# A change to a kernel

A Trainium2 kernel in raw Bass. Each change is traced through the code before it is run; then its result is given, and at the end why.

## The inputs

The reference program's inputs, by name, type and shape:

~~~text
x: float32 [8, 256, 512]
ctx_2048: float32 [8, 256, 512]
L0_xattn_ssm_kernel: float32 [32, 512]
L0_xattn_D: float32 [32]
L0_ffn_gate_w: float32 [16, 512]
L0_ffn_w_gate: float32 [16, 512, 352]
L0_ffn_w_up: float32 [16, 512, 352]
L0_ffn_w_down: float32 [16, 352, 512]
L0_ffn_sw_gate: float32 [512, 704]
L0_ffn_sw_up: float32 [512, 704]
L0_ffn_sw_down: float32 [704, 512]
~~~

## The kernel

This version passes the check below. Parts that the changes do not touch are left out, as marked.

~~~python
import concourse.bass as bass
from concourse import mybir
from contextlib import ExitStack
fp32 = mybir.dt.float32
fp32r = mybir.dt.float32r
bf16 = mybir.dt.bfloat16
int32 = mybir.dt.int32
ALU = mybir.AluOpType
ACT = mybir.ActivationFunctionType
AX = mybir.AxisListType
P = 128
PASSES = ((0, 0), (0, 1), (1, 0))
def wait(eng, sem, value):
    if not (isinstance(value, int) and value <= 0):
        eng.wait_ge(sem, value)
def xattn_moe_kernel(nc, x, ctx, taps, skip, gate_w, w_gate, w_up, w_down, sw_gate, sw_up, sw_down, out):
    B, ROWS, L = x.shape
    H = taps.shape[0]
    HD = ROWS // H
    E, _, I = w_gate.shape
    IS = sw_gate.shape[1]
    CAP, TOPK, EPS = 256, 4, 1e-5
    T = B * ROWS
    LB = L // P
    GH = 4
    GR = GH * HD
    NG = H // GH
    TR = P // B
    TT = GR // TR
# ... lines 30 to 34 left out
    SJ = -(-IS // P)
    SK = [min(P, IS - j * P) for j in range(SJ)]
    ORDER = [SJ - 1] + list(range(SJ - 1))
    REST = SK[-1]
    UP = IS + E
# ... lines 40 to 42 left out
    NT = NG * TT
# ... lines 44 to 55 left out
    with es:
        def sem(name):
            return es.enter_context(nc.semaphore(name))
# ... lines 59 to 100 left out
        sw = place("sw", [P, LB, 2, UP + IS], fp32r)
        sd = place("sd", [P, SJ, 2, L], fp32r)
# ... lines 103 to 106 left out
        midh = place("midh", [P, SJ, CAP], fp32r)
        midl = place("midl", [P, SJ, CAP], fp32r)
        ffn_end = cursor[0]
        cursor[0] = stage_at
        sw_raw = place("sw_raw", [P, 2, 2 * IS], fp32)
        cursor[0] = ffn_end
        yo = place("yo", [P, TT, L], fp32)
        x1 = place("x1", [P, 2, TT, L], fp32)
# ... lines 115 to 169 left out
        slot_b = place("slot_b", [P, HALVES], fp32)
        idx_g = [place(f"idx_g{k}", [P, HALVES], int32) for k in range(2)]
        idx_s = [place(f"idx_s{k}", [P, HALVES], int32) for k in range(2)]
        wts_g = [place(f"wts_g{k}", [P, HALVES], fp32) for k in range(2)]
        wts_s = [place(f"wts_s{k}", [P, HALVES], fp32) for k in range(2)]
        cursor[0] = shared_at
        raw_w = [raw_w0, place("raw_w1", [P, LB, 2 * I], fp32)]
        raw_d = [raw_d0, place("raw_d1", [P, EJ, L], fp32)]
        ew = [ew0, place("ew1", [P, LB, 2, 2 * I], fp32r)]
# ... lines 179 to 184 stand in the diff
        egu = [gu[:, 0, :], gu[:, 1, :], yb[:, 3, :]]
        taps_in, taps_out = sem("taps_in"), sem("taps_out")
        gate_in = sem("gate_in")
        swraw_in = [sem("swraw_in0"), sem("swraw_in1")]
        sd_in = sem("sd_in")
        ctx_in, x_in = sem("ctx_in"), sem("x_in")
        toep_in = [sem("toep_in0"), sem("toep_in1")]
        xn_out, out_out = sem("xn_out"), sem("out_out")
        raw_in = [sem("raw_in0"), sem("raw_in1")]
        rawd_in = [sem("rawd_in0"), sem("rawd_in1")]
        rows_in = [sem("rows_in0"), sem("rows_in1")]
        added = sem("added")
        consts = sem("consts")
        pad_ok, skip_ok, taps_hl = sem("pad_ok"), sem("skip_ok"), sem("taps_hl")
        gate_t, gate_h, gate_l = sem("gate_t"), sem("gate_h"), sem("gate_l")
        sw_h, sw_l = sem("sw_h"), sem("sw_l")
# ... lines 201 to 214 left out
        gu_mm, sil_ok, mid_ok, mid_h, mid_l = sem("gu_mm"), sem("sil_ok"), sem("mid_ok"), sem("mid_h"), sem("mid_l")
        rest_l = sem("rest_l")
        dn_mm, dn_ok = sem("dn_mm"), sem("dn_ok")
# ... lines 218 to 230 left out
        SW_PIECES = LB + SJ // 2
# ... lines 232 to 235 left out
        def _(sp):
# ... lines 237 to 244 left out
            def load_toep(n, k):
                h = toep_dram[n]
                src = bass.AP(h.tensor, h.offset, [[1, P], [TW, 2], [1, L]])
                sp.dma_start(toep[k][:].bitcast(fp32), src).then_inc(toep_in[k], 16)
            def load_shared(piece):
                if piece < LB:
                    rows = slice(piece * P, (piece + 1) * P)
                    sp.dma_start(sw_raw[:, piece % 2, 0:IS], sw_gate[rows, :]).then_inc(swraw_in[piece % 2], 16)
                    sp.dma_start(sw_raw[:, piece % 2, IS:2 * IS], sw_up[rows, :]).then_inc(swraw_in[piece % 2], 16)
# ... lines 254 to 262 stand in the diff
                    sp.dma_start(dst_g[g, t], src[:, t, :]).then_inc(signal, 16)
            def steps(g, heads, post, chunk, ahead):
                for hl in range(GH):
                    if heads:
                        n = GH * g + hl
                        if not (isinstance(n, int) and n + 2 >= H):
                            sp.wait_ge(conv, n + 1)
                            load_toep(n + 2, hl % 2)
                    if hl == 0 and post:
                        store(xn_g, xn, g - 1, t_nrm, xn_out, TT * (g - 1))
                    if hl == 0 and chunk:
                        store(out_g, yo, g - 2, dn_ok, out_out, TT * (g - 2))
                    if hl == 1 and ahead:
                        wait(sp, x1_ok, TT * g)
                        wait(sp, c_tr, TT * (g + 2))
                        load_group(g + 2)
# ... lines 279 to 290 left out
            load_shared(0)
            load_shared(1)
            def load_split_slot(piece, high, low):
                sp.wait_ge(sw_h, high)
                sp.wait_ge(sw_l, low)
                load_shared(piece)
            sp.wait_ge(conv, 1)
            load_toep(2, 0)
            sp.wait_ge(conv, 2)
            load_toep(3, 1)
            load_split_slot(2, 1, 1)
            sp.wait_ge(conv, 3)
            load_toep(4, 0)
            load_split_slot(3, 2, 2)
# ... lines 305 to 322 stand in the diff
            load_toep(9, 1)
            steps(2, True, True, True, True)
            with sp.Fori(3, NG - 2) as g:
                steps(g, True, True, True, True)
            steps(NG - 2, True, True, True, False)
            steps(NG - 1, True, True, True, False)
            steps(NG, False, True, True, False)
            def load_raw_w(e, k):
                sp.dma_start(raw_w[k][:, :, 0:I], wg_e[e]).then_inc(raw_in[k], 16)
# ... lines 332 to 343 left out
            sp.wait_ge(gu_mm, SJ * NG)
            load_raw_w(1, 1)
            load_raw_d(1, 1)
            store(out_g, yo, NG - 1, dn_ok, out_out, TT * (NG - 1))
# ... lines 348 to 360 left out
        def _(pe):
# ... lines 362 to 365 left out
            def convolve(n, hl):
                s = hl % 2
                pe.wait_ge(kv_h, n + 1)
                if isinstance(n, int) and n == 0:
# ... lines 370 to 372 left out
                pe.wait_ge(toep_in[s], 16 * ((n - s) // 2 + 1) if isinstance(n, int) else n * 8 + (16 - 8 * s))
                wait(pe, d_mul, n)
                for lb in range(LB):
                    steps = [(m, a, b) for m in range(lb + 1) for a, b in PASSES]
                    for i, (m, a, b) in enumerate(steps):
                        d = (LB - 1 - lb + m) * P
                        rhs = (kvh, kvl)[b]
                        last = pe.matmul(yb[:, lb, 0:PW], toep[s][:, a, d:d + P], rhs[:, s, m, :],
                                         start=(i == 0), stop=(i == len(steps) - 1))
# ... lines 382 to 405 left out
            def router_waits(g):
                pe.wait_ge(lgT_ok, g + 1)
                pe.wait_ge(n_l, TT * g + TT)
                if not isinstance(g, int) or g < NG - 1:
                    pe.wait_ge(k_ev, TT * g + TT * 2)
            def router(g):
                at = SK[-1]
                for t in range(TT):
                    last = pe.transpose(mb[:, 1, t * E:(t + 1) * E], lgT[at:at + E, t * P:(t + 1) * P],
                                        ident[at:at + E, at:at + E])
                last.then_inc(lg_tr, 1)
            def gate_up(g, i):
                j = ORDER[i]
                if isinstance(g, int) and g == 0 and i == 0:
                    pe.wait_ge(sw_h, LB)
                    pe.wait_ge(sw_l, LB - len(POOL_PIECES))
                    pe.wait_ge(sw_lp, len(POOL_PIECES))
# ... lines 423 to 429 stand in the diff
                    pe.wait_ge(lgT_ok, g + 1)
                for u in range(2):
                    m = SK[j] + (E if j == SJ - 1 and u == 0 else 0)
                    for c in range(LB):
                        for a, b in PASSES:
                            col = u * UP + j * P
                            last = pe.matmul(gu[0:m, i % 2, u * GT:(u + 1) * GT], sw[:, c, a, col:col + m],
                                             xT[:, c, b, :], start=(c == 0 and (a, b) == PASSES[0]),
# ... lines 438 to 456 stand in the diff
                    mixed_out(g - 1, g)
                if chunk:
                    down(g - 2)
                if post and chunk:
                    normalised(g - 1)
                convolve(GH * g + 1, 1)
                if post and not chunk:
                    normalised(g - 1)
                if prep:
                    prep_ctx(g + 1)
                if post:
                    gate_up(g - 1, 0)
                    gate_up(g - 1, 1)
                convolve(GH * g + 2, 2)
                if post:
                    router_waits(g - 1)
                    gate_up(g - 1, 2)
                    router(g - 1)
                    gate_up(g - 1, 3)
                if prep:
                    prep_q(g + 1)
                convolve(GH * g + 3, 3)
                if post:
                    gate_up(g - 1, 4)
                    gate_up(g - 1, 5)
# ... lines 482 to 497 left out
            steps(1, True, True, False)
            pe.wait_ge(sw_h, SW_PIECES)
            pe.wait_ge(sw_l, SW_PIECES - len(POOL_PIECES))
            steps(2, True, True, True)
            with pe.Fori(3, NG - 1) as g:
                steps(g, True, True, True)
            steps(NG - 1, False, True, True)
# ... lines 505 to 517 left out
            for i in range(3, SJ):
# ... lines 519 to 528 left out
            def rows_t(e, k):
                pe.wait_ge(rows_in[k], 16 * HALVES * ((e - k) // 2) + 16 * HALVES if isinstance(e, int)
                           else e * (8 * HALVES) + (16 - 8 * k) * HALVES)
                for h in range(HALVES):
                    wait(pe, g_l, HALVES * e - HALVES + h + 1)
                    transposes(yb[:, h, :], lambda c: xg[k][:, h, c * P:(c + 1) * P]).then_inc(g_tr, 1)
            def expert_gu(e, k, j):
                m = EK[j]
                if j == 0:
                    pe.wait_ge(ew_h, LB * e + LB)
# ... lines 539 to 544 stand in the diff
                        for a, b in PASSES:
                            col = u * I + j * P
                            last = pe.matmul(egu[j][0:m, u * CAP:(u + 1) * CAP], ew[k][:, c, a, col:col + m],
                                             xgT[k][:, c, b, :], start=(c == 0 and (a, b) == PASSES[0]),
                                             stop=(c == LB - 1 and (a, b) == PASSES[-1]))
                last.then_inc(e_mm, 1)
            def expert_down(e, k):
                pe.wait_ge(e_midh, EJ * e + EJ)
                pe.wait_ge(e_midl, EJ * e + EJ)
                pe.wait_ge(ed_h, e + 1)
                pe.wait_ge(ed_l, e + 1)
                for h in range(HALVES):
                    wait(pe, e_ok, HALVES * e - HALVES + h + 1)
                    for j in range(EJ):
                        for a, b in PASSES:
                            lhs = (midh, midl)[a]
                            last = pe.matmul(mb[:, h, :], lhs[0:EK[j], EJ * k + j, h * P:(h + 1) * P],
                                             ed[k][0:EK[j], j, b, :], start=(j == 0 and (a, b) == PASSES[0]),
                                             stop=(j == EJ - 1 and (a, b) == PASSES[-1]))
                    last.then_inc(e_dn, 1)
            def unit(e, k, before, next1, next2):
# ... lines 566 to 568 left out
                    slots(e + 2)
                if next1:
                    rows_t(e + 1, 1 - k)
                else:
                    expert_gu(e, k, 2)
                if before:
                    expert_down(e - 1, 1 - k)
                if next1:
                    expert_gu(e, k, 2)
# ... lines 578 to 586 stand in the diff
                unit(2 * i, 0, True, True, True)
                unit(2 * i + 1, 1, True, True, True)
            unit(E - 2, 0, True, True, False)
            unit(E - 1, 1, True, False, False)
            expert_down(E - 1, 1)
        @block.scalar
        def _(act):
            def split_shared(piece):
                s = piece % 2
                if piece < LB:
                    act.wait_ge(swraw_in[s], 32 * (piece // 2 + 1))
                    act.activation(sw[:, piece, 0, 0:IS], sw_raw[:, s, 0:IS], ACT.Copy)
                    act.activation(sw[:, piece, 0, UP:UP + IS], sw_raw[:, s, IS:2 * IS], ACT.Copy).then_inc(sw_h, 1)
                else:
                    act.wait_ge(sd_in, 32 * (piece - LB + 1) + (16 if piece == SW_PIECES - 1 else 0))
# ... lines 602 to 608 stand in the diff
            def norm_q(g):
                act.wait_ge(x_rs, g + 1)
                for t in range(TT):
                    wait(act, q_tr, TT * (g - 1) + t + 1)
                    norm(xq[:, t, ::-1], x_t[:, bass.ds(g % 3, 1), t, :].rearrange("p s l -> p (s l)"), t,
                         xrs, xnb, x_nrm)
            def norm_tokens(g):
                act.wait_ge(t_rs, g + 1)
                wait(act, n_tr, TT * g)
                wait(act, xn_out, 16 * TT * g)
                for t in range(TT):
                    norm(xn[:, t, :], x1[:, bass.ds(g % 2, 1), t, :].rearrange("p s l -> p (s l)"), t,
                         trs, tnb, t_nrm)
            def evacuate(dst, g, arrived, signal, free, free_at):
                for t in range(TT):
# ... lines 624 to 626 left out
                    act.activation(tile, mb[:, t, :].rearrange("p (c w) -> p c w", c=LB), ACT.Copy).then_inc(signal, 1)
            def round_kv(n, s):
                if isinstance(n, int) and n == 0:
# ... lines 630 to 633 left out
                act.activation(kvh[:, s, :, :], kv[:, s, :, :], ACT.Copy).then_inc(kv_h, 1)
            def silu(g, i):
                m = SK[ORDER[i]]
                act.wait_ge(gu_mm, SJ * g + i + 1)
                wait(act, mid_ok, SJ * g + max(i - 1, 0))
                act.activation(sil[0:m, i % 2, :], gu[0:m, i % 2, 0:GT], ACT.Silu).then_inc(sil_ok, 1)
                if i == 0:
                    wait(act, lg_tr, g)
                    act.activation(lgT[m:m + E, :], gu[m:m + E, 0, 0:GT], ACT.Copy).then_inc(lgT_ok, 1)
            def round_mid(g, i):
                j = ORDER[i]
                m = SK[j]
                act.wait_ge(mid_ok, SJ * g + i + 1)
                wait(act, dn_mm, TT * g)
                act.activation(midh[0:m, j, :], mid[0:m, i % 2, :], ACT.Copy).then_inc(mid_h, 1)
            def round_tokens(g):
                for t in range(TT):
                    act.wait_ge(n_tr, TT * g + t + 1)
                    wait(act, gu_mm, SJ * g)
                    act.activation(xT[:, :, 0, t * P:(t + 1) * P], mb[:, t, :].rearrange("p (c k) -> p c k", c=LB),
                                   ACT.Copy).then_inc(n_h, 1)
            def keep_scores(g):
                act.wait_ge(lg_tr, g + 1)
                act.activation(logits[:, bass.ds(g, 1), :].rearrange("p a e -> p (a e)"), mb[:, 1, 0:TT * E],
                               ACT.Copy).then_inc(lg_ok, 1)
# ... lines 659 to 662 left out
            def steps(g, prep, post, extra=()):
                for piece in extra[0:1]:
                    split_shared(piece)
                round_kv(GH * g + 2, 0)
                if post:
                    norm_tokens(g - 1)
                    round_tokens(g - 1)
                if not prep:
                    exponents(0)
                for piece in extra[1:2]:
                    split_shared(piece)
                round_kv(GH * g + 3, 1)
                if prep:
                    evacuate(kT, g + 1, c_tr, k_ev, kv_m, GH * g - 1)
                if post:
                    for i in range(2):
                        silu(g - 1, i)
                        round_mid(g - 1, i)
                if prep:
                    round_kv(GH * g + 4, 0)
                    norm_q(g + 1)
# ... lines 684 to 690 stand in the diff
                        round_mid(g - 1, i)
                if prep:
                    evacuate(qT, g + 1, q_tr, q_ev, d_mul, GH * g)
                    round_kv(GH * g + 5, 1)
                for piece in extra[3:4]:
                    split_shared(piece)
                if post:
                    for i in range(4, 6):
                        silu(g - 1, i)
                        round_mid(g - 1, i)
            evacuate(kT, 0, c_tr, k_ev, c_tr, 0)
            round_kv(0, 0)
            round_kv(1, 1)
            norm_q(0)
            evacuate(qT, 0, q_tr, q_ev, q_tr, 0)
            act.wait_ge(gate_t, 1)
# ... lines 707 to 713 stand in the diff
            steps(NG - 1, False, True)
            norm_tokens(NG - 1)
            round_tokens(NG - 1)
            silu(NG - 1, 0)
            keep_scores(NG - 1)
            exponents(1)
            def split_w(e, k, c):
                act.wait_ge(raw_in[k], 32 * ((e - k) // 2) + 32 if isinstance(e, int) else e * 16 + (32 - 16 * k))
                wait(act, e_mm, EJ * e - EJ)
                act.activation(ew[k][:, c, 0, :], raw_w[k][:, c, :], ACT.Copy).then_inc(ew_h, 1)
            def split_d(e, k):
                act.wait_ge(rawd_in[k], 32 * ((e - k) // 2) + 32 if isinstance(e, int) else e * 16 + (32 - 16 * k))
                wait(act, e_dn, HALVES * e - HALVES)
                act.activation(ed[k][:, 0:2, 0, :], raw_d[k][:, 0:2, :], ACT.Copy)
                act.activation(ed[k][0:EK[2], 2, 0, :], raw_d[k][0:EK[2], 2, :], ACT.Copy).then_inc(ed_h, 1)
            def weigh(e, k):
                act.wait_ge(kept, e + 1)
                for h in range(HALVES):
                    act.wait_ge(e_dn, HALVES * e + h + 1)
                    wait(act, added, 16 * HALVES * e)
                    act.activation(yo[:, h, :], mb[:, h, :], ACT.Copy, scale=wts_s[k][:, h:h + 1]).then_inc(e_ok, 1)
            def round_rows(e, k):
                for h in range(HALVES):
                    act.wait_ge(g_tr, HALVES * e + h + 1)
                    wait(act, e_mm, EJ * e - EJ)
                    act.activation(xgT[k][:, :, 0, h * P:(h + 1) * P],
                                   yb[:, h, :].rearrange("p (c n) -> p c n", c=LB), ACT.Copy).then_inc(g_h, 1)
            def e_silu(e, k, j):
                m, s = EK[j], (EJ * k + j) % 2
                act.wait_ge(e_mm, EJ * e + j + 1)
                wait(act, e_mid, EJ * e + j - 1)
                act.activation(sil[0:m, s, :], egu[j][0:m, 0:CAP], ACT.Silu).then_inc(e_sil, 1)
            def e_round(e, k, j):
                m, s = EK[j], (EJ * k + j) % 2
                act.wait_ge(e_mid, EJ * e + j + 1)
                wait(act, e_dn, HALVES * e - HALVES)
                act.activation(midh[0:m, EJ * k + j, :], mid[0:m, s, :], ACT.Copy).then_inc(e_midh, 1)
            def unit(e, k, before, next1):
# ... lines 752 to 758 stand in the diff
                e_round(e, k, 0)
                e_silu(e, k, 1)
                e_round(e, k, 1)
                if next1:
                    round_rows(e + 1, 1 - k)
                else:
                    e_silu(e, k, 2)
                    e_round(e, k, 2)
                if before:
                    weigh(e - 1, 1 - k)
                if next1:
                    e_silu(e, k, 2)
            for i in range(SJ):
                if i:
                    silu(NG - 1, i)
                round_mid(NG - 1, i)
                if i in (2, 3):
# ... lines 776 to 783 stand in the diff
            with act.Fori(1, E // 2 - 1) as i:
                unit(2 * i, 0, True, True)
                unit(2 * i + 1, 1, True, True)
            unit(E - 2, 0, True, True)
            unit(E - 1, 1, True, False)
            weigh(E - 1, 1)
        @block.gpsimd
        def _(pool):
            made = [0]
# ... lines 793 to 808 left out
            def inverse(rs, nb, ve, nm, steps, ready, count, used, signal):
                pool.wait_ge(ready, count)
                wait(pool, used, TT * (count - 1))
                pool.tensor_tensor(rs[:], ve[:], half_neg[:], ALU.pow).then_inc(steps, 1)
                pool.wait_ge(steps, count)
# ... lines 814 to 818 left out
            def pairs(n, g, hl):
# ... lines 820 to 822 left out
                if isinstance(n, int) and n == 2:
# ... lines 824 to 827 left out
                for d in range(HD):
                    w = (HD - d) * B
                    last = pool.tensor_tensor(kv[:, s, :, POFF[d]:POFF[d] + w], src[:, :, 0:w],
# ... lines 831 to 838 left out
            def low_mid(g, i):
                j = ORDER[i]
                m = SK[j]
                pool.wait_ge(mid_h, SJ * g + i + 1)
                wait(pool, dn_mm, TT * g)
                pool.tensor_tensor(midl[0:m, j, :], mid[0:m, i % 2, :], midh[0:m, j, :].bitcast(fp32), ALU.subtract)\
                    .then_inc(mid_l, 1)
            def steps(g, prep, post, chunk):
                if chunk:
                    low_mid(g - 2, 4)
                    low_mid(g - 2, 5)
                pairs(GH * g + 2, g, 2)
                if post:
                    inverse_t(g - 1)
                low_kv(GH * g + 2, 0)
                pairs(GH * g + 3, g, 3)
                low_kv(GH * g + 3, 1)
                if prep:
                    pairs(GH * g + 4, g + 1, 0)
                if post:
                    low_mid(g - 1, 1)
                if prep:
                    inverse_x(g + 1)
                    low_kv(GH * g + 4, 0)
                    pairs(GH * g + 5, g + 1, 1)
                if post:
                    low_mid(g - 1, 2)
                    low_mid(g - 1, 3)
                if prep:
                    low_kv(GH * g + 5, 1)
# ... lines 869 to 871 left out
            steps(0, True, False, False)
            for piece in POOL_PIECES:
                pool.wait_ge(sw_h, piece + 1)
                for to, at in ((0, 0), (UP, IS)):
                    last = pool.tensor_tensor(sw[:, piece, 1, to:to + IS], sw_raw[:, piece % 2, at:at + IS],
                                              sw[:, piece, 0, to:to + IS].bitcast(fp32), ALU.subtract)
                last.then_inc(sw_lp, 1)
            steps(1, True, True, False)
            steps(2, True, True, True)
            with pool.Fori(3, NG - 1) as g:
                steps(g, True, True, True)
            steps(NG - 1, False, True, True)
# ... lines 884 to 903 left out
            def scatter(e, k):
                wait(pool, added, 16 * HALVES * e)
                for h in range(HALVES):
                    if isinstance(e, int):
# ... lines 908 to 914 left out
                    pool.indirect_dma_start(out_rows, bass.IndirectOffsetOnAxis(idx_s[k][:, h:h + 1], 0),
                                            yo[:, h, :], None, bounds_check=T - 1, oob_is_err=False,
# ... lines 917 to 924 left out
            def e_low(e, k, j):
# ... lines 926 to 928 left out
                pool.tensor_tensor(midl[0:m, EJ * k + j, :], mid[0:m, s, :],
                                   midh[0:m, EJ * k + j, :].bitcast(fp32), ALU.subtract).then_inc(e_midl, 1)
            def unit(e, k, before, next2):
# ... lines 932 to 938 left out
                if isinstance(e, int) and e == E - 1:
# ... lines 940 to 942 left out
            for i in range(1, SJ):
# ... lines 944 to 958 left out
        def _(dve):
# ... lines 960 to 964 left out
            def split_shared(piece):
                s = piece % 2
                dve.wait_ge(sw_h, piece + 1)
                if piece < LB:
                    for to, at in ((0, 0), (UP, IS)):
                        last = dve.tensor_tensor(sw[:, piece, 1, to:to + IS], sw_raw[:, s, at:at + IS],
                                                 sw[:, piece, 0, to:to + IS].bitcast(fp32), ALU.subtract)
                    last.then_inc(sw_l, 1)
# ... lines 973 to 979 stand in the diff
                for t in range(TT):
                    dve.bn_stats(st[:, t, :], tile(t))
                dve.drain()
                for t in range(TT):
                    dve.bn_aggr(mv[:, t, :], st[:, t, :])
                dve.drain()
                dve.tensor_scalar(nm[:], mv[:, :, 0:1].rearrange("p t a -> p (t a)"), -1.0, None, ALU.mult)
                dve.tensor_scalar(ve[:], mv[:, :, 1:2].rearrange("p t a -> p (t a)"), EPS, None, ALU.add)\
# ... lines 988 to 990 left out
            def x1_tile(g, t):
                return x1[:, bass.ds(g % 2, 1), t, :].rearrange("p s l -> p (s l)")
# ... lines 993 to 997 left out
            def multiply(n, g, hl):
# ... lines 999 to 1003 left out
                for d in range(HD):
                    w = (HD - d) * B
                    last = dve.tensor_tensor(prod[:, s, :, d, d * B:HD * B], yb[:, :, POFF[d]:POFF[d] + w],
                                             q[:, :, 0:w], ALU.mult)
                    if d:
                        last = dve.tensor_tensor(prod[:, s, :, HD - d, 0:w], yb[:, :, POFF[d]:POFF[d] + w],
# ... lines 1010 to 1018 left out
            def add_x(g):
                for t in range(TT):
                    dve.wait_ge(o_tr, TT * g + t + 1)
                    wait(dve, dn_ok, TT * (g - 1))
# ... lines 1023 to 1027 left out
            def low_tokens(g):
                for t in range(TT):
                    dve.wait_ge(n_h, TT * g + t + 1)
                    wait(dve, gu_mm, SJ * g)
                    cols = slice(t * P, (t + 1) * P)
                    dve.tensor_tensor(xT[:, :, 1, cols], mb[:, t, :].rearrange("p (c n) -> p c n", c=LB),
                                      xT[:, :, 0, cols].bitcast(fp32), ALU.subtract).then_inc(n_l, 1)
            def middle(g, i):
                m = SK[ORDER[i]]
                dve.wait_ge(sil_ok, SJ * g + i + 1)
                wait(dve, mid_h, SJ * g + max(i - 1, 0))
                wait(dve, mid_l, (SJ - 1) * g + max(i - 2, 0))
                if i == 2:
                    dve.wait_ge(rest_l, g + 1)
                dve.tensor_tensor(mid[0:m, i % 2, :], sil[0:m, i % 2, :], gu[0:m, i % 2, GT:2 * GT], ALU.mult)\
                    .then_inc(mid_ok, 1)
            def low_rest(g):
                dve.wait_ge(mid_h, SJ * g + 1)
                wait(dve, dn_mm, TT * g)
                dve.tensor_tensor(midh[REST:2 * REST, SJ - 1, :], mid[0:REST, 0, :],
                                  midh[0:REST, SJ - 1, :].bitcast(fp32), ALU.subtract).then_inc(rest_l, 1)
            def chunk_sum(g, tiles=range(TT)):
                for t in tiles:
                    dve.wait_ge(dn_mm, TT * g + t + 1)
                    wait(dve, out_out, 16 * TT * g)
                    dve.tensor_tensor(yo[:, t, :], gu[:, t, :], x1_tile(g, t), ALU.add).then_inc(dn_ok, 1)
# ... lines 1054 to 1133 left out
            def values(first, last):
                cols = slice(first * NT, last * NT)
                for h in range(HALVES):
                    end = dve.tensor_tensor(VH[:, cols, h, :], V[:, cols, :],
                                            in_half[:, h, cols].unsqueeze(2)
                                            .broadcast_to([P, cols.stop - cols.start, 6]), ALU.mult)
                link(end)
            def steps(g, prep, post, chunk, extra=()):
                if chunk:
                    add_x(g - 1)
                if not prep:
                    start_round_one()
                multiply(GH * g, g, 0)
                if post and not chunk:
                    add_x(g - 1)
                if chunk:
                    chunk_sum(g - 2, [0])
                add_up(GH * g, g, 0)
                if chunk:
                    chunk_sum(g - 2, [1])
                if isinstance(g, int) and g == 0:
                    dve.wait_ge(gate_h, 1)
                    dve.tensor_tensor(sw[:, :, 1, IS:UP], mb[:, 0, 0:LB * E].rearrange("p (c e) -> p c e", c=LB),
                                      sw[:, :, 0, IS:UP].bitcast(fp32), ALU.subtract).then_inc(gate_l, 1)
                if post:
                    low_tokens(g - 1)
                for piece in extra[0:1]:
                    split_shared(piece)
                for hl in range(1, GH):
                    multiply(GH * g + hl, g, hl)
                    if post:
                        middle(g - 1, 2 * hl - 2)
                    add_up(GH * g + hl, g, hl)
                    if post and hl == 1:
                        low_rest(g - 1)
                    if post:
                        middle(g - 1, 2 * hl - 1)
# ... lines 1171 to 1177 stand in the diff
            dve.memset(carrier_d[:], 0.0)
            dve.wait_ge(taps_in, 32)
            dve.wait_ge(pad_ok, 1)
            link(dve.tensor_copy(pad[:, 0:L], tap_rows[:, ::-1]))
            link(dve.tensor_tensor(pad[:, L - 1:L], pad[:, L - 1:L], skip_t[:], ALU.add))
            link(dve.tensor_copy(padhl[:, 0, :], pad[:]))
            dve.tensor_tensor(padhl[:, 1, :], pad[:], padhl[:, 0, :].bitcast(fp32), ALU.subtract).then_inc(taps_hl, 1)
            dve.wait_ge(k_ev, TT)
            for d in range(HD):
                w = (HD - d) * B
                last = dve.tensor_tensor(kv[:, 0, :, POFF[d]:POFF[d] + w], kT[:, 0, :, 0:w],
# ... lines 1189 to 1191 left out
            dve.wait_ge(kv_h, 1)
            dve.tensor_tensor(kvl[:, 0, :, :], kv[:, 0, :, :], kvh[:, 0, :, :].bitcast(fp32), ALU.subtract)\
                .then_inc(kv0_l, 1)
            dve.wait_ge(consts, N_CONST)
            dve.tensor_scalar(row_i[:, 1:2], row_i[:, 0:1], B - 1, None, ALU.bitwise_and)
            link(dve.tensor_scalar(row_i[:, 2:3], row_i[:, 0:1], B.bit_length() - 1, None, ALU.logical_shift_right))
            link(dve.tensor_copy(row_f[:], row_i[:]))
            dve.tensor_scalar(later_row[:], col_i[:], row_f[:, 0:1], None, ALU.is_gt)
            dve.tensor_scalar(earlier_b[:], colmod_i[:], row_f[:, 1:2], None, ALU.is_gt)
# ... lines 1201 to 1207 stand in the diff
            steps(NG - 1, False, True, True)
            add_x(NG - 1)
            top(0)
# ... lines 1211 to 1218 stand in the diff
                    col = e * NT + t
                    last = dve.tensor_scalar(onehot[:, t, :], iota_c[:], rank_in[:, bass.ds(col, 1)], None,
                                             ALU.is_equal)
                last.then_inc(oh_ok, 1)
            def decode(e, k):
                dve.wait_ge(sl_mm, e + 1)
                wait(dve, rows_in[k], 16 * HALVES * ((e - k) // 2) if isinstance(e, int)
                     else e * (8 * HALVES) - 8 * k * HALVES)
                wait(dve, dec[2], e)
# ... lines 1228 to 1240 left out
            def keep_slots(e, k):
                wait(dve, added, 16 * HALVES * (e - 1) if isinstance(e, int) else e * (16 * HALVES) - 16 * HALVES)
# ... lines 1243 to 1251 left out
            def low_rows(e, k):
                for h in range(HALVES):
                    dve.wait_ge(g_h, HALVES * e + h + 1)
                    wait(dve, e_mm, EJ * e - EJ)
                    cols = slice(h * P, (h + 1) * P)
                    dve.tensor_tensor(xgT[k][:, :, 1, cols], yb[:, h, :].rearrange("p (c n) -> p c n", c=LB),
                                      xgT[k][:, :, 0, cols].bitcast(fp32), ALU.subtract).then_inc(g_l, 1)
# ... lines 1259 to 1265 left out
            def unit(e, k, before, next1, next2):
# ... lines 1267 to 1271 left out
                if next1:
# ... lines 1273 to 1278 left out
                if next1:
                    low_w(e + 1, 1 - k, 2)
                    low_rows(e + 1, 1 - k)
# ... lines 1282 to 1295 left out
            places()
            values(0, 2)
            middle(NG - 1, 3)
            one_hot(0)
            middle(NG - 1, 4)
            decode(0, 0)
            middle(NG - 1, 5)
            one_hot(1)
            for c in range(LB):
# ... lines 1305 to 1313 stand in the diff
                unit(2 * i, 0, True, True, True)
                unit(2 * i + 1, 1, True, True, True)
            unit(E - 2, 0, True, True, False)
            unit(E - 1, 1, True, False, False)
            dve.wait_ge(e_ok, HALVES * E)
_INS = ['x', 'ctx_2048', 'L0_xattn_ssm_kernel', 'L0_xattn_D', 'L0_ffn_gate_w', 'L0_ffn_w_gate', 'L0_ffn_w_up',
        'L0_ffn_w_down', 'L0_ffn_sw_gate', 'L0_ffn_sw_up', 'L0_ffn_sw_down']
_OUTS = [((8, 256, 512), 'float32')]
def kernel(**inputs):
# ... lines 1323 to 1339 left out
~~~

## The check

Each version is built for the chip and then run in the instruction-level simulator with its race detector on. The run must end, and the outputs must be finite and agree with the reference within bounds. A version can fail by a data race, a semaphore race, a deadlock, NaN or inf, wrong values, a read of memory that it has not written, or a refusal by the build. The simulator fills memory that was never written with NaN and refuses most reads of bytes that still belong to an earlier tile.

## Change 1, to the kernel above

~~~diff
--- before.py
+++ after.py
@@ -179,6 +179,8 @@
         assert cursor[0] <= shared_at + LB * 2 * (UP + IS) * 4
         ed = [ed0, place("ed1", [P, EJ, 2, L], fp32r)]
         xgT = [xT, place("xgT1", [P, LB, 2, CAP], fp32r)]
+        def raw_down(piece):
+            return x1[:, 1, :, :] if piece == LB + 1 else yo[:]
         yb = es.enter_context(nc.psum_tensor("yb", [P, LB, 512], fp32))
         gu = es.enter_context(nc.psum_tensor("gu", [P, 2, 512], fp32))
         mb = es.enter_context(nc.psum_tensor("mb", [P, 2, 512], fp32))
@@ -254,9 +256,9 @@
                 else:
                     for h in range(2):
                         j = 2 * (piece - LB) + h
-                        sp.dma_start(yo[0:SK[j], h, :], sw_down[j * P:j * P + SK[j], :]).then_inc(sd_in, 16)
+                        sp.dma_start(raw_down(piece)[0:SK[j], h, :], sw_down[j * P:j * P + SK[j], :]).then_inc(sd_in, 16)
                         if j == SJ - 1:
-                            sp.dma_start(yo[REST:2 * REST, h, :], sw_down[j * P:IS, :]).then_inc(sd_in, 16)
+                            sp.dma_start(raw_down(piece)[REST:2 * REST, h, :], sw_down[j * P:IS, :]).then_inc(sd_in, 16)
             def store(dst_g, src, g, done, signal, count):
                 for t in range(TT):
                     wait(sp, done, count + t + 1)
@@ -305,18 +307,18 @@
             sp.wait_ge(c_tr, TT * 2)
             load_group(2)
             load_shared(LB)
+            load_shared(LB + 1)
             sp.wait_ge(conv, 4)
             load_toep(5, 1)
             sp.wait_ge(conv, 5)
             load_toep(6, 0)
-            load_split_slot(LB + 1, LB + 1, LB - 1)
+            load_split_slot(LB + 2, LB + 1, LB - 1)
             sp.wait_ge(conv, 6)
             load_toep(7, 1)
             store(xn_g, xn, 0, t_nrm, xn_out, 0)
             sp.wait_ge(x1_ok, TT)
             sp.wait_ge(c_tr, TT * 3)
             load_group(3)
-            load_split_slot(LB + 2, LB + 2, LB)
             sp.wait_ge(conv, 7)
             load_toep(8, 0)
             sp.wait_ge(conv, 8)
@@ -423,7 +425,7 @@
                 pe.wait_ge(n_h, TT * g + TT)
                 pe.wait_ge(n_l, TT * g + TT)
                 if i < TT:
-                    wait(pe, dn_ok, TT * g)
+                    wait(pe, dn_ok, TT * (g - 1) + i + 1)
                 else:
                     wait(pe, mid_ok, SJ * g + i - 1)
                 if i == TT:
@@ -438,19 +440,24 @@
                                              stop=(c == LB - 1 and (a, b) == PASSES[-1]))
                 last.then_inc(gu_mm, 1)
             def down(g, tiles=range(TT)):
-                pe.wait_ge(mid_h, SJ * g + SJ)
-                pe.wait_ge(mid_l, (SJ - 1) * g + SJ - 1)
+                first = g == NG - 1 if isinstance(g, int) else False
+                pe.wait_ge(mid_h, SJ * g + SJ - (1 if first else 0))
+                pe.wait_ge(mid_l, (SJ - 1) * g + SJ - 1 - (1 if first else 0))
                 pe.wait_ge(rest_l, g + 1)
                 for t in tiles:
                     cols = slice(t * P, (t + 1) * P)
+                    pe.matmul(gu[:, t, :], midh[0:2 * REST, SJ - 1, cols], sd[0:2 * REST, SJ - 1, 0, :],
+                              start=True, stop=False)
+                    pe.matmul(gu[:, t, :], midh[0:REST, SJ - 1, cols], sd[0:REST, SJ - 1, 1, :],
+                              start=False, stop=False)
                     for j in range(SJ - 1):
+                        if first and t == 0 and j == SJ - 2:
+                            pe.wait_ge(mid_h, SJ * g + SJ)
+                            pe.wait_ge(mid_l, (SJ - 1) * g + SJ - 1)
                         for a, b in PASSES:
-                            pe.matmul(gu[:, t, :], (midh, midl)[a][:, j, cols], sd[:, j, b, :],
-                                      start=(j == 0 and (a, b) == PASSES[0]), stop=False)
-                    pe.matmul(gu[:, t, :], midh[0:2 * REST, SJ - 1, cols], sd[0:2 * REST, SJ - 1, 0, :],
-                              start=False, stop=False)
-                    pe.matmul(gu[:, t, :], midh[0:REST, SJ - 1, cols], sd[0:REST, SJ - 1, 1, :],
-                              start=False, stop=True).then_inc(dn_mm, 1)
+                            last = pe.matmul(gu[:, t, :], (midh, midl)[a][:, j, cols], sd[:, j, b, :],
+                                             start=False, stop=(j == SJ - 2 and (a, b) == PASSES[-1]))
+                    last.then_inc(dn_mm, 1)
             def steps(g, prep, post, chunk):
                 convolve(GH * g, 0)
                 if post:
@@ -539,6 +546,8 @@
                     pe.wait_ge(ew_l, LB * e + LB)
                     pe.wait_ge(g_h, HALVES * e + HALVES)
                     pe.wait_ge(g_l, HALVES * e + HALVES)
+                if isinstance(e, int) and e == 0 and j < TT:
+                    pe.wait_ge(dn_ok, TT * (NG - 1) + j + 1)
                 wait(pe, e_mid, EJ * e - EJ + j + 1)
                 for u in range(2):
                     for c in range(LB):
@@ -578,9 +587,8 @@
             slots(0)
             down(NG - 1, [0])
             slots(1)
+            rows_t(0, 0)
             down(NG - 1, [1])
-            rows_t(0, 0)
-            pe.wait_ge(dn_ok, TT * NG)
             unit(0, 0, False, True, True)
             unit(1, 1, True, True, True)
             with pe.Fori(1, E // 2 - 1) as i:
@@ -602,7 +610,7 @@
                     for h in range(2):
                         j = 2 * (piece - LB) + h
                         m = SK[j] if j < SJ - 1 else 2 * REST
-                        last = act.activation(sd[0:m, j, 0, :], yo[0:m, h, :], ACT.Copy)
+                        last = act.activation(sd[0:m, j, 0, :], raw_down(piece)[0:m, h, :], ACT.Copy)
                     last.then_inc(sw_h, 1)
             def norm(dst, src, t, rs, nb, signal):
                 act.activation(dst, src, ACT.Identity, bias=nb[:, t:t + 1], scale=rs[:, t:t + 1]).then_inc(signal, 1)
@@ -684,7 +692,8 @@
                 if post:
                     keep_scores(g - 1)
                 for piece in extra[2:3]:
-                    split_shared(piece)
+                    if piece:
+                        split_shared(piece)
                 if post:
                     for i in range(2, 4):
                         silu(g - 1, i)
@@ -707,7 +716,7 @@
             act.activation(sw[:, :, 0, IS:UP], mb[:, 0, 0:LB * E].rearrange("p (c e) -> p c e", c=LB), ACT.Copy)\
                 .then_inc(gate_h, 1)
             steps(0, True, False, (0, 1, 2, 3))
-            steps(1, True, True, (4, 5, 6))
+            steps(1, True, True, (4, 5, None, 6))
             steps(2, True, True)
             with act.Fori(3, NG - 1) as g:
                 steps(g, True, True)
@@ -752,7 +761,7 @@
                 if before:
                     e_round(e - 1, 1 - k, 2)
                 split_d(e, k)
-                if next1:
+                if next1 and not (isinstance(e, int) and e == 0):
                     for c in range(LB):
                         split_w(e + 1, 1 - k, c)
                 e_silu(e, k, 0)
@@ -776,8 +785,11 @@
                     split_w(0, 0, i - 2)
             split_w(0, 0, 2)
             split_w(0, 0, 3)
+            for c in range(LB):
+                split_w(1, 1, c)
+            act.wait_ge(gu_mm, SJ * NG)
+            round_rows(0, 0)
             act.wait_ge(dn_mm, TT * NG)
-            round_rows(0, 0)
             act.wait_ge(out_out, 16 * TT * NG)
             unit(0, 0, False, True)
             unit(1, 1, True, True)
@@ -973,7 +985,7 @@
                 else:
                     for h in range(2):
                         j = 2 * (piece - LB) + h
-                        last = dve.tensor_tensor(sd[0:SK[j], j, 1, :], yo[0:SK[j], h, :],
+                        last = dve.tensor_tensor(sd[0:SK[j], j, 1, :], raw_down(piece)[0:SK[j], h, :],
                                                  sd[0:SK[j], j, 0, :].bitcast(fp32), ALU.subtract)
                     last.then_inc(sw_l, 1)
             def stats(tile, st, mv, ve, nm, signal):
@@ -1171,7 +1183,8 @@
                     if prep and hl == 1:
                         prep_stats(g + 1)
                     for piece in extra[hl:hl + 1]:
-                        split_shared(piece)
+                        if piece:
+                            split_shared(piece)
                     if not prep and hl == 1:
                         softmax(0)
                         find(0)
@@ -1201,7 +1214,7 @@
             link(dve.tensor_scalar(same_b[:], colmod_i[:], row_f[:, 1:2], None, ALU.is_equal))
             link(dve.tensor_tensor(before_in_b[:], same_b[:], later_row[:], ALU.mult))
             steps(0, True, False, False, (0, 1))
-            steps(1, True, True, False, (4, 5, 6))
+            steps(1, True, True, False, (4, 5, None, 6))
             steps(2, True, True, True)
             with dve.Fori(3, NG - 1) as g:
                 steps(g, True, True, True)
@@ -1211,8 +1224,8 @@
             choose(0)
             chunk_sum(NG - 2, [0])
             weights(0)
+            low_tokens(NG - 1)
             chunk_sum(NG - 2, [1])
-            low_tokens(NG - 1)
             def one_hot(e):
                 wait(dve, sl_mm, e)
                 for t in range(NT):
@@ -1305,9 +1318,9 @@
                 low_w(0, 0, c)
             chunk_sum(NG - 1, [0])
             decode(1, 1)
+            low_rows(0, 0)
             values(2, E)
             chunk_sum(NG - 1, [1])
-            low_rows(0, 0)
             unit(0, 0, False, True, True)
             unit(1, 1, True, True, True)
             with dve.Fori(1, E // 2 - 1) as i:
~~~

### Trace

1. Hunks in order.
 - `raw_down`: raw rows of shared piece LB+1 go to `x1[:, 1]`, other down pieces stay in `yo`.
 - `load_shared`: DMA destinations change; signal stays `sd_in`.
 - SP: `load_shared(LB + 1)` directly after `load_shared(LB)`; piece LB+2 now under `load_split_slot(LB + 2, LB + 1, LB - 1)`; the old later load is gone.
 - `gate_up`: `dn_ok` wait is per bank of `gu`.
 - `down`: remainder block first, last block waited for late in the final group.
 - `expert_gu`: `dn_ok` waits for e=0; PE tail puts `rows_t(0, 0)` before `down(NG-1, [1])` and drops the full `dn_ok` wait.
 - ACT: source of the `sd` split, `if piece`, `(4, 5, None, 6)`, `split_w(1, 1, c)` and `round_rows(0, 0)` hoisted.
 - DVE: same source and extras, `low_tokens(NG-1)` and `low_rows(0, 0)` hoisted.

2. Sizes. `gate_up(..., 0..5)` gives SJ=6; L=512 gives LB=4; SW_PIECES=4+3=7. Pieces 4, 5, 6 are the down pieces. DVE takes 0 and 1 in group 0, so `POOL_PIECES` holds two pieces if it covers 2 and 3 (its line is not printed).

3. Memory for piece 5. Could `x1[:, 1]` be live? `x1_tile(g, t)` uses `g % 2`, so group 0 uses half 0. Half 1 is first written for group 1 by `add_x(1)`, at the start of DVE `steps(2)`. DVE reads piece 5 in `steps(1)` after `sw_h` 6, which follows ACT's read. Both reads precede the overwrite. Any other names placed over those bytes would lie in unprinted lines.

4. Memory for piece 6. It overwrites piece 4's bytes in `yo`. The wait is `sw_h >= 5` and `sw_l >= 3`: pieces 0 to 4 high, and 0, 1, 4 low by DVE. Both readers are finished. `chunk_sum(0)` writes `yo` in `steps(2)`, after the DVE split of piece 6. The bytes are ordered, provided each split waits for its own DMA.

5. That proviso: what does `sd_in` prove? ACT waits `32 * (piece - LB + 1) + (16 if last)`: 32 for piece 4, 64 for piece 5, 112 for piece 6. Each row block DMA adds 16: two for piece 4, two for piece 5, three for piece 6. Total 112 matches.

6. Formerly piece 5 was issued by `load_split_slot(LB + 1, LB + 1, LB - 1)`. `sw_h >= 5` holds only after ACT passed `sd_in >= 32`, when only two DMAs had been issued, so 32 meant piece 4. Piece 6 was similarly held behind `sw_h >= 6`. Never were two pieces' increments outstanding together.

7. Now four DMAs are outstanding on `sd_in`: 16+16 for piece 4 and 16+16 for piece 5. Is there a wait between them? The printed lines are `load_shared(LB)` then `load_shared(LB + 1)`, nothing between. Thus 32 can be made of, for example, 16 from piece 4's first block and 16 from piece 5's first block, with `yo[:, 1]` not landed. ACT then copies `yo[0:m, 1, :]` while the DMA writes it.

8. Could the common SP queue close that? The Trainium skill's DMA page states that completion is not FIFO per issuing engine and that two DMAs in flight sharing one semaphore can satisfy the earlier count early; it asks for one semaphore per in-flight slot. The row slots of this kernel follow that rule: `swraw_in`, `toep_in`, `raw_in`. `sd_in` is a single semaphore. The suspicion stands.

9. Second instance. Piece 6 waits only for piece 4's split. Piece 5 may still be in flight, so `sd_in >= 64` can be met by 32 + 16 + 16 from a piece 6 block. The same wait is ambiguous again.

10. `gate_up`, i<2: `gu[:, i]` was last written by `down(g-1)` tile i and read by `chunk_sum(g-1, [i])`, giving `dn_ok = 2(g-1)+i+1`. For g=0 the value is -1 or 0 and is skipped; for g=3, i=0 it is 5, i=1 it is 6. The exact bank reader is covered.

11. `down`, final group: waits `mid_h` 6g+5 and `mid_l` 5g+4. `ORDER` is 5,0,1,2,3,4, so only block j=4 is missing, and it is waited for at t=0, j=4. Bank 0 was last used by i=4; `mid_h` 6g+5 implies `middle(g, 4)` read it. Bank 1 starts after `mid_h` 6g+6. The start flag sits on the first matmul with a full 128-partition output, so accumulation is right.

12. Extras: `if piece` would skip piece 0, but 0 is taken by `extra[0:1]`, which has no test. Piece 2 in ACT group 0 is truthy. Piece 6 falls in `extra[3:4]` on ACT and hl=3 on DVE, both before PE waits `SW_PIECES`.

13. Tail. `split_w(1, 1, c)` waits `raw_in[1]` 32, loaded after `gu_mm >= SJ*NG`; the assertion puts `ew1` inside the `sw` region, whose last reader is then finished. `round_rows(0, 0)` writes `xT` after the same `gu_mm` count. DVE `low_rows(0, 0)` needs `g_h`, then ACT, then PE `rows_t(0, 0)`; PE reaches it after `down([0])` and `slots(1)`, without needing `chunk_sum([1])`. No cycle shows. `expert_gu(0, 0, j)` waits `dn_ok` 2(NG-1)+j+1 for banks 0 and 1.

14. DVE `low_tokens(NG-1)` before `chunk_sum(NG-2, [1])`: `gate_up(NG-1, 1)` still waits the latter, and `down(NG-2)` precedes it on PE. No loop closes on the printed lines.

15. Weighing: every hoist is covered except the reuse of `sd_in`. Its missing order does not depend on schedule: the piece 5 DMAs carry nothing after ACT's wait for 32. The forecast is a semaphore race on `sd_in`, with the related data race on `yo` as its consequence. The residual doubt is whether the detector treats same-queue DMAs as ordered.

Verdict before the run: it fails with a semaphore race (chance of passing: 20 in 100).

### Result

The version failed with a semaphore race.

~~~text
SemaphoreRace: Activation (I-3682) waits for semaphore $105 sd_in >= 32, which can be met by SP (I-190) (incremented it to 16), SP (I-191) (incremented it to 32) and also by SP (I-192) (incremented it to 48), SP (I-193) (incremented it to 64): on hardware the wait may pass after either.
~~~

## Trying a fix

Step 7 found it: SP I-190 and I-191 are piece LB's two loads, I-192 and I-193 piece LB + 1's, all on `sd_in`, so Activation I-3682's wait for 32 is ambiguous. Step 9 adds piece LB + 2. Signals by slot keep both loads early.

~~~diff
--- before.py
+++ after.py
@@ -190,4 +190,5 @@
         swraw_in = [sem("swraw_in0"), sem("swraw_in1")]
         sd_in = sem("sd_in")
+        sd_ins = [sd_in, sem("sd_in1")]
         ctx_in, x_in = sem("ctx_in"), sem("x_in")
         toep_in = [sem("toep_in0"), sem("toep_in1")]
@@ -257,7 +258,7 @@
                     for h in range(2):
                         j = 2 * (piece - LB) + h
-                        sp.dma_start(raw_down(piece)[0:SK[j], h, :], sw_down[j * P:j * P + SK[j], :]).then_inc(sd_in, 16)
+                        sp.dma_start(raw_down(piece)[0:SK[j], h, :], sw_down[j * P:j * P + SK[j], :]).then_inc(sd_ins[piece % 2], 16)
                         if j == SJ - 1:
-                            sp.dma_start(raw_down(piece)[REST:2 * REST, h, :], sw_down[j * P:IS, :]).then_inc(sd_in, 16)
+                            sp.dma_start(raw_down(piece)[REST:2 * REST, h, :], sw_down[j * P:IS, :]).then_inc(sd_ins[piece % 2], 16)
             def store(dst_g, src, g, done, signal, count):
                 for t in range(TT):
@@ -607,5 +608,5 @@
                     act.activation(sw[:, piece, 0, UP:UP + IS], sw_raw[:, s, IS:2 * IS], ACT.Copy).then_inc(sw_h, 1)
                 else:
-                    act.wait_ge(sd_in, 32 * (piece - LB + 1) + (16 if piece == SW_PIECES - 1 else 0))
+                    act.wait_ge(sd_ins[s], 32 * ((piece - LB) // 2 + 1) + (16 if piece == SW_PIECES - 1 else 0))
                     for h in range(2):
                         j = 2 * (piece - LB) + h
~~~

With LB = 4, pieces 4 and 6 signal slot 0 and piece 5 signals slot 1. The waits become 32, 32 and 80. Piece 6 is issued only after `sw_h` reaches 5, hence after the first wait for 32, so no foreign increment can meet a count. One semaphore is added, which should fit. The remaining risk is a second fault in the hoisted tail or in left-out users of the `x1` bytes. Chance of passing: 83 in 100.

The patched version passed the check.

The pass confirms that separating the counts by slot removes the race; the patched version was not run on a chip. The patch is a cure: slot 0 counts 32 and then 80, slot 1 counts 32, and no wait or order is added beyond that. Piece 5 is still issued early; only one more semaphore is spent. The change's other hunks passed together, none tested alone. The forecast's doubt about the `x1` bytes rested on left-out lines.

## Why change 1 failed

The deciding rule is stated by the Trainium skill's DMA page: completion is not FIFO per issuing engine, and each in-flight slot needs its own semaphore. Before the change, the wait for `sw_h` to reach LB + 1 = 5 protected these lines, because ACT signals that count only after passing `sd_in` 32.

A chip could be harmed: by that page ACT could round stale rows of `yo` into `sd`. Not run on a chip.

The trace in hindsight. The forecast before the run was right. Step 7 decided it, and step 8 closed the escape through the common SP queue. The recounts in steps 4 and 5 hold: 32, 64 and 112 for the old waits, and `sw_h` 5 with `sw_l` 3 for piece 6. The second instance, in step 9, follows from the code but is not in the message; the patched version lacks it, because piece 5 has its own semaphore. The result settles the residual doubt in step 15 for this wait: the detector does not treat these DMAs of one queue as incrementing `sd_in` in order. Steps 2 and 3 rest partly on unprinted lines, for `POOL_PIECES` and for other names over the `x1` bytes. The pass found no fault in the simulator with those accesses.

To carry over. When a DMA load is issued earlier, so that two loads are in flight together, check whether they increment the same semaphore and whether the removed wait was what kept the first load's count unambiguous. A separate destination buffer does not separate the counts.
